# A change to a kernel

A Trainium2 kernel in raw Bass. Each change is traced through the code before it is run; then its result is given, and at the end why.

## The inputs

The reference program's inputs, by name, type and shape:

~~~text
L0_attn_x: float32 [2, 1024, 256]
L0_attn_Wq: float32 [256, 256]
L0_attn_Wk: float32 [64, 256]
L0_attn_Wv: float32 [64, 256]
L0_attn_memory: float32 [64, 64]
L0_attn_memory_norm: float32 [64, 1]
L0_attn_memory_weight: float32 [1]
L0_ffn_router_w: float32 [32, 256]
L0_ffn_w_gate: float32 [32, 128, 256]
L0_ffn_w_up: float32 [32, 128, 256]
L0_ffn_w_down: float32 [32, 256, 128]
L1_attn_wq: float32 [256, 256]
L1_attn_wk: float32 [256, 256]
L1_attn_wv: float32 [256, 256]
L1_attn_wo: float32 [256, 256]
L1_attn_fq1_w: float32 [16, 16]
L1_attn_fq1_b: float32 [16]
L1_attn_fq2_w: float32 [16, 16]
L1_attn_fq2_b: float32 [16]
L1_attn_fk1_w: float32 [16, 16]
L1_attn_fk1_b: float32 [16]
L1_attn_fk2_w: float32 [16, 16]
L1_attn_fk2_b: float32 [16]
L1_attn_norm_w: float32 [16]
L1_ffn_w_gate: float32 [1024, 256]
L1_ffn_w_up: float32 [1024, 256]
L1_ffn_w_down: float32 [256, 1024]
~~~

## The kernel

This version passes the check below. Parts that the changes do not touch are left out, as marked.

~~~python
from collections import namedtuple
from contextlib import ExitStack
import concourse.bass as bass
from concourse import mybir
F32 = mybir.dt.float32
BF16 = mybir.dt.bfloat16
I32 = mybir.dt.int32
U32 = mybir.dt.uint32
ALU = mybir.AluOpType
ACT = mybir.ActivationFunctionType
AX = mybir.AxisListType
P = 128
EPS = 1e-5
BATCH, SEQ, D = 2, 1024, 256
TOKENS = BATCH * SEQ
TILES = TOKENS // P
KD = D // P
NQ, NKV, DH = 4, 8, 8
HEADS = BATCH * NKV
DKV = NKV * DH
SM_SCALE = DH ** -0.5
PIECES = 3
PROD_ROWS = PIECES * PIECES * DH
STACK = 96
HALF = 512
# ... lines 26 to 31 left out
def wait(engine, sem, value):
    if not isinstance(value, int) or value > 0:
        engine.wait_ge(sem, value)
def wait_own(pool, passed, sem, value):
    wait(pool, sem, value)
    if not isinstance(value, int):
        pool.sem_inc(passed, 1)
class Chain:
    def __init__(self, engine, sem, base=0):
        self.engine, self.sem, self.base, self.n = engine, sem, base, 0
    def link(self, instruction):
# ... lines 43 to 49 stand in the diff
        bn = ctx.enter_context(nc.sbuf_tensor(f"{tag}_bn", [P, TILES, 6], F32))
# ... lines 51 to 62 stand in the diff
                last.then_inc(var_ready, 1)
                dve.wait_ge(var_ready, 1)
                dve.tensor_scalar(sd[:, :, 0], g.mean_var[:, :, 1], EPS, None, ALU.add).then_inc(var_ready, 1)
                dve.wait_ge(sqrt_done, 1)
                dve.reciprocal(y[:, :, 0], sd[:, :, 1]).then_inc(rstd_done, 1)
                dve.wait_ge(rstd_done, 1)
                dve.tensor_tensor(y[:, :, 1], y[:, :, 0], y[:, :, 0], ALU.mult).then_inc(rstd_done, 1)
                dve.wait_ge(rstd_done, 2)
                dve.tensor_tensor(y[:, :, 2], y[:, :, 1], sd[:, :, 0], ALU.mult).then_inc(rstd_done, 1)
                dve.wait_ge(rstd_done, 3)
                dve.tensor_scalar(y[:, :, 3], y[:, :, 2], -0.5, 1.5, ALU.mult, ALU.add).then_inc(rstd_done, 1)
                dve.wait_ge(rstd_done, 4)
                dve.tensor_tensor(g.rstd[:, :], y[:, :, 3], y[:, :, 0], ALU.mult).then_inc(rstd_done, 1)
            @block.scalar
# ... lines 77 to 106 stand in the diff
        sb = lambda name, shape, dt: ctx.enter_context(nc.sbuf_tensor(name, shape, dt))
        sem = lambda name: ctx.enter_context(nc.semaphore(name))
        bank = [ctx.enter_context(nc.psum_tensor(f"prj{i}", [P, HALF], F32)) for i in range(8)]
        xn = sb("xn", [P, CHUNK_TILES, D], F32)
        xt = sb("xt", [P, KD, HALF], F32)
        qp = sb("qp", [P, KD, PIECES, HALF], BF16)
        kp = sb("kp", [DKV, PIECES, HALF], BF16)
# ... lines 114 to 118 left out
        sigma = sb("sigma", [P, KD, HALF], F32)
        rden = sb("rden", [P, CHUNK_TILES * NQ], F32)
        wden = sb("wden", [P, CHUNK_TILES, KD, 2], F32)
# ... lines 122 to 128 stand in the diff
        def chunks(engine, body):
            body(0, True)
            with engine.Fori(1, CHUNKS - 1) as n:
                body(n, True)
            body(CHUNKS - 1, False)
        def part(c):
            return (slice(0, DKV), kp[:, :, :]) if c == 2 else (slice(0, P), qp[:, c, :, :])
        with nc.Block() as block:
            @block.vector
            def _(dve):
                def normalise(n):
                    wait(dve, s.xt_ps, 2 * n)
                    wait(dve, s.xn_stored, 16 * n)
                    for t in range(CHUNK_TILES):
                        dve.tensor_scalar(xn[:, t, :], g.acc[:, bass.ds(n * 4 + t, 1), :],
# ... lines 144 to 152 left out
                def elu(n, c):
                    own = Chain(dve, s.dve_own, LINKS * n + 2 + 4 * c)
                    dve.wait_ge(s.th_ready, (2 * n + c + 1) * 2)
                    wait(dve, s.mem_ps, n)
# ... lines 157 to 161 left out
                    dve.scalar_tensor_tensor(out=sigma[:, c, :], in0=bank[2 + c][:, :], scalar=0.0, in1=res,
                                             op0=ALU.max, op1=ALU.add).then_inc(s.sigma_ready, 1)
                def memory_part(n):
                    dve.wait_ge(s.mem_ps, n + 1)
                    dve.reciprocal(rden[:, :], bank[5][:, 0:CHUNK_TILES * NQ]).then_inc(s.rden_ready, 1)
                    dve.wait_ge(s.rden_ready, 2 * n + 1)
                    dve.tensor_scalar(wden[:].rearrange("p t c g -> p (t c g)"), rden[:, :], g.w[:, 0:1], None,
                                      ALU.mult).then_inc(s.rden_ready, 1)
                    dve.wait_ge(s.rden_ready, 2 * n + 2)
                    wait(dve, s.acc_added, n)
                    for c in range(KD):
                        dve.tensor_tensor(amem[:, :, c, :, :],
                                          bank[6 + c][:, :].rearrange("p (t g e) -> p t g e", t=CHUNK_TILES, g=2),
                                          wden[:, :, c, :].unsqueeze(3).to_broadcast([P, CHUNK_TILES, 2, DKV]),
                                          ALU.mult).then_inc(s.amem_ready, 1)
# ... lines 177 to 187 left out
                own = Chain(dve, s.dve_own)
# ... lines 189 to 192 left out
                memory_part(CHUNKS - 1)
            @block.scalar
            def _(act):
                def keep_rows(n):
                    wait(act, s.vr_ps, n)
                    for k in range(KD):
                        act.wait_ge(s.xt_ps, 2 * n + k + 1)
                        act.activation(xt[:, k, :], bank[k][:, :], ACT.Copy).then_inc(s.xt_ready, 1)
                def body(n, more):
                    wait(act, s.stored, STORES * n)
                    for c in range(3):
                        rows, pieces = part(c)
                        act.wait_ge(s.q_ps, 3 * n + c + 1)
                        first = act.activation(pieces[:, 0, :], bank[2 + c][rows, :], ACT.Copy)
                        if c < 2:
                            first = act.activation(qneg[:, c, :], bank[2 + c][:, :], ACT.Relu, scale=-1.0)
                        first.then_inc(s.piece0, 1)
                    for c in range(3):
# ... lines 211 to 214 left out
                    for c in range(KD):
                        wait(act, s.sigma_ready, 2 * n)
                        act.activation(th[:, c, :], qneg[:, c, :], ACT.Tanh, scale=-0.5).then_inc(s.th_ready, 1)
                        act.activation(ex[:, c, :], qneg[:, c, :], ACT.Exp, scale=-1.0).then_inc(s.th_ready, 1)
                    act.wait_ge(s.vr_ps, n + 1)
                    vr = bank[5][:, :].rearrange("p (t c) -> p t c", t=CHUNK_TILES)
                    act.activation(g.vp[:, bass.ds(n * 4, 4), :], vr[:, :, 0:DKV], ACT.Copy, scale=g.w[:, 1:2])
                    act.activation(g.logits[:, bass.ds(n * 4, 4), :], vr[:, :, DKV:DKV + 32],
# ... lines 223 to 225 left out
                act.activation(gate[:, 0:1], g.mw[:], ACT.Exp, scale=-1.0).then_inc(s.gate_exp, 1)
# ... lines 227 to 230 left out
            def _(pe):
                def turn(n):
                    pe.wait_ge(s.xn_ready, 4 * n + 4)
                    wait(pe, s.xt_ready, 2 * n)
                    for k in range(KD):
                        for t in range(CHUNK_TILES):
                            last = pe.transpose(bank[k][:, t * P:(t + 1) * P], xn[:, t, k * P:(k + 1) * P], g.ident[:])
                        last.then_inc(s.xt_ps, 1)
                def project_qk(n, c):
                    w = g.wk if c == 2 else g.wq
                    cols = slice(0, DKV) if c == 2 else slice(c * P, (c + 1) * P)
                    rows, _ = part(c)
                    if c < 2:
                        wait(pe, s.sigma_ready, 2 * n - 1 + c)
# ... lines 245 to 250 left out
                def project_vr(n):
                    wait(pe, s.rden_ready, 2 * n)
                    for t in range(CHUNK_TILES):
                        for k in range(KD):
                            last = pe.matmul(bank[5][:, t * P:(t + 1) * P], xt[:, k, t * P:(t + 1) * P], g.wvr[:, k, :],
                                             start=(k == 0), stop=(k == KD - 1))
                    last.then_inc(s.vr_ps, 1)
                def memory(n):
                    pe.wait_ge(s.sigma_ready, 2 * n + 2)
                    wait(pe, s.amem_ready, 2 * n)
                    pe.wait_ge(s.vr_read, n + 1)
                    for c in range(KD):
                        for t in range(CHUNK_TILES):
                            pe.matmul(bank[6 + c][:, t * P:(t + 1) * P], sigma[:, c, t * P:(t + 1) * P], g.mem[:],
                                      start=True, stop=True)
                    for t in range(CHUNK_TILES):
                        for c in range(KD):
                            o = (t * KD + c) * 2
                            last = pe.matmul(bank[5][:, o:o + 2], sigma[:, c, t * P:(t + 1) * P], g.memn[:],
                                             start=True, stop=True)
                    last.then_inc(s.mem_ps, 1)
# ... lines 272 to 278 left out
                    if more:
                        turn(n + 1)
                turn(0)
                chunks(pe, body)
# ... lines 283 to 297 stand in the diff
                    rows = g.acc[:, bass.ds(n * 4, 4), :]
                    pool.tensor_tensor(rows, rows, amem[:].rearrange("p t c g e -> p t (c g e)"),
                                       ALU.add).then_inc(s.acc_added, 1)
                def body(n, more):
                    for c in range(3):
                        rows, pieces = part(c)
                        wait_own(pool, g.passed, s.piece1, 3 * n + c + 1)
                        pool.tensor_tensor(pieces[:, 2, :], rest[rows, c, :], pieces[:, 1, :],
                                           ALU.subtract).then_inc(s.piece2, 1)
                    if not isinstance(n, int) or n > 0:
                        add_memory(n - 1)
                chunks(pool, body)
                add_memory(CHUNKS - 1)
            @block.sync
            def _(sp):
                def body(n, more):
                    sp.wait_ge(s.xn_ready, 4 * n + 4)
                    sp.dma_start(a.xn_rows[:, bass.ds(n * 4, 4), :], xn[:]).then_inc(s.xn_stored, 16)
                    for c in range(KD):
                        sp.wait_ge(s.piece2, 3 * n + c + 1)
                        for p in range(PIECES):
                            for q in range(2):
                                dst = a.q_pieces[p, bass.ds(n, 1), :, 2 * c + q, :]
                                sp.dma_start(dst.rearrange("x r s -> (x r) s"),
                                             qp[q * DKV:(q + 1) * DKV, c, p, :]).then_inc(s.stored, 16)
                    sp.wait_ge(s.piece2, 3 * n + 3)
                    dst = a.k_pieces[:, bass.ds(n, 1), :, :]
                    sp.dma_start(dst.rearrange("p x r s -> (x r) p s"), kp[:]).then_inc(s.stored, 16)
                chunks(sp, body)
                sp.wait_ge(s.xn_stored, 4 * 16)
                sp.wait_ge(s.stored, 4 * STORES)
def attention(nc, g, a, b, beside):
    heads = NKV
    units = 2 * heads
    pairs = heads // 2
    STEPS = SEQ // P
    MAXES = 2 * NQ * CHUNK_TILES
    with nc.cleanup_on_exit(), ExitStack() as ctx:
        sb = lambda name, shape, dt: ctx.enter_context(nc.sbuf_tensor(f"{name}_b{b}", shape, dt))
        sem = lambda name: nc.alloc_semaphore(f"{name}_b{b}")
# ... lines 338 to 342 left out
        q_stack, k_max, k_st, v_stack = g.q_stack, g.k_max, g.k_st, g.v_stack
# ... lines 344 to 346 left out
        m_pieces = [sb(f"m_pieces{i}", [NQ * CHUNK_TILES, PIECES, P], BF16) for i in range(2)]
        m_rest = sb("m_rest", [NQ * CHUNK_TILES, P], F32)
        o_sb = [sb(f"o_sb{i}", [P, HALF], F32) for i in range(2)]
        out = [sb(f"out{i}", [P, CHUNK_TILES, NQ, DH], F32) for i in range(4)]
        rsum = sb("rsum", [P, CHUNK_TILES, NQ], F32)
        q_loaded = [sem(f"q_loaded{i}") for i in range(4)]
        km_loaded = [sem(f"km_loaded{i}") for i in range(2)]
        kt_loaded = [sem(f"kt_loaded{i}") for i in range(2)]
        m_loaded = [sem(f"m_loaded{i}") for i in range(2)]
        names = ("st_done exp_done mx_done max_read negm_done mt_done mt_read m_pieces_ready pv_done "
                 "o_copied ot_done norm_done v_ready m_own rsum_done joined")
        s = named(names, lambda n: sem("a_" + n))
        def each_pair(engine, body):
            body(0)
            with engine.Fori(1, pairs - 1) as j:
# ... lines 362 to 365 left out
        with nc.Block() as block:
            @block.sync
            def _(sp):
                def load_q_unit(buf, half, head):
                    src = a.q_pieces_by_head[:, 2 * b + half, bass.ds(head, 1), :, :]
                    for copy in range(PIECES):
                        rows = slice(copy * PIECES * DH, (copy + 1) * PIECES * DH)
                        sp.dma_start(q_stack[buf][rows, :, :].rearrange("r q s -> r (q s)"),
                                     src.rearrange("p x d c -> p (x d) c")).then_inc(q_loaded[buf], 16)
                def load_k(stack, sem, head):
                    for p in range(PIECES):
                        rows = slice(p * PIECES * DH, (p + 1) * PIECES * DH)
                        for half in range(2):
                            src = a.k_pieces_by_head[p, 2 * b + half, bass.ds(head, 1), :, :]
                            sp.dma_start(stack[rows, half * HALF:(half + 1) * HALF],
                                         src.to_broadcast([PIECES, DH, HALF])).then_inc(sem, 16)
                load_k(k_max[0], km_loaded[0], 0)
                load_q_unit(0, 0, 0)
                load_q_unit(1, 1, 0)
                load_k(k_st[0], kt_loaded[0], 0)
                load_k(k_max[1], km_loaded[1], 1)
                load_q_unit(2, 0, 1)
                def body(j):
                    for k in range(4):
# ... lines 390 to 393 left out
                        if k % 2 == 0 and after(j, w, k, 2):
                            wait(sp, s.st_done, 2 * STEPS * w)
                            load_k(k_st[(k // 2 + 1) % 2], kt_loaded[(k // 2 + 1) % 2], 2 * j + k // 2 + 1)
                            if after(j, w, k, 4):
                                sp.wait_ge(s.mx_done, MAXES * (w + 2))
                                load_k(k_max[k // 2], km_loaded[k // 2], 2 * j + k // 2 + 2)
                        if after(j, w, k, 1):
                            send_max((k + 1) % 4, (k + 1) % 2, w + 1)
                def send_max(buf, par, w):
                    sp.wait_ge(s.m_pieces_ready, w + 1)
                    for p in range(PIECES):
                        row = q_stack[buf][PROD_ROWS + p:PROD_ROWS + p + 1, :, :]
# ... lines 406 to 433 left out
            def _(pe):
                def max_scores(buf, w, j2, m):
                    tile, half = m // 2, m % 2
                    if m == 0:
                        pe.wait_ge(q_loaded[buf], 16 * PIECES * (j2 + 1))
                        pe.wait_ge(km_loaded[buf // 2], 32 * PIECES * (j2 + 1))
# ... lines 440 to 448 left out
                def turn_max(par, w, ahead):
# ... lines 450 to 452 left out
                    pe.transpose(m_bank[0:NQ * CHUNK_TILES, 0:P], neg_max[par][:, :], g.ident[:]).then_inc(s.mt_done, 1)
                def scores(k, w, j, n, pair, between=None):
                    wait(pe, s.exp_done, 2 * STEPS * w + 2 * n + pair - 1)
                    if n == 0 and pair == 0:
                        pe.wait_ge(m_loaded[k % 2], 16 * PIECES * (2 * j + k // 2 + 1))
                        pe.wait_ge(kt_loaded[k // 2], 32 * PIECES * (j + 1))
# ... lines 459 to 513 left out
            def _(act):
                def copy_outputs(par, w):
                    act.wait_ge(s.pv_done, STEPS * (w + 1))
                    wait(act, s.ot_done, w - 1)
                    act.activation(o_sb[par][:, :], o_bank[:, :], ACT.Copy).then_inc(s.o_copied, 1)
                def body(j):
                    for k in range(4):
                        w = 4 * j + k
                        for n in range(STEPS):
                            for pair in range(2):
                                act.wait_ge(s.st_done, 2 * STEPS * w + 2 * n + pair + 1)
                                wait(act, s.pv_done, STEPS * w + n - 1)
                                act.activation(probs[n % 2][:, 2 * pair:2 * pair + 2, :], st_bank[pair][:, :, :],
                                               ACT.Exp, scale=SM_SCALE).then_inc(s.exp_done, 1)
                            if n == 0 and not (isinstance(j, int) and j == 0 and k == 0):
                                copy_outputs((k + 1) % 2, w - 1)
                each_pair(act, body)
                copy_outputs((units - 1) % 2, units - 1)
            @block.vector
            def _(dve):
# ... lines 534 to 543 left out
                def split_max(par, w, sent, links):
                    own = Chain(dve, s.m_own, links)
                    dve.wait_ge(s.mt_done, w + 1)
                    wait(dve, m_loaded[par], 16 * PIECES * sent)
# ... lines 548 to 553 left out
                def normalise(w, k):
                    dve.wait_ge(s.ot_done, w + 1)
                    turned = t_bank[:, :].rearrange("p (t q c) -> p t q c", t=CHUNK_TILES, q=NQ)
                    dve.reciprocal(rsum[:, :, :], turned[:, :, :, DH]).then_inc(s.rsum_done, 1)
# ... lines 558 to 584 left out
EXPERTS, TOP_K, INNER = 32, 4, 128
ROW_TILES = TOKENS * TOP_K // P + EXPERTS
def dispatch(nc, g, a):
    with ExitStack() as ctx:
        sb = lambda name, shape, dt=F32: ctx.enter_context(nc.sbuf_tensor(name, shape, dt))
        sem = lambda name: ctx.enter_context(nc.semaphore(name))
# ... lines 591 to 600 left out
        before = sb("before", [P, P])
# ... lines 602 to 613 left out
        s = named(names, lambda n: sem("d_" + n))
        with nc.Block() as block:
            @block.gpsimd
            def _(pool):
                pool.memset(zeros[:], 0.0).then_inc(s.consts, 1)
                pool.iota(lane[:], [[1, EXPERTS]], base=0, channel_multiplier=0,
                          allow_small_or_imprecise_dtypes=True).then_inc(s.consts, 1)
                pool.iota(tile_no[:], [[1, ROW_TILES]], base=0, channel_multiplier=0,
                          allow_small_or_imprecise_dtypes=True).then_inc(s.consts, 1)
                pool.iota(g.row_no[:], [[P, TILES]], base=0, channel_multiplier=1,
                          allow_small_or_imprecise_dtypes=True).then_inc(s.consts, 1)
                pool.memset(ones[:], 1.0).then_inc(s.consts, 1)
                pool.wait_ge(s.consts, 5)
                pool.affine_select(out=before[:], in_=ones[:], compare_op=ALU.is_gt, fill=0.0, base=0,
                                   pattern=[[1, P]], channel_multiplier=-1).then_inc(s.consts, 1)
            @block.sync
            def _(sp):
                sp.wait_ge(s.consts, 1)
                sp.dma_start(a.slot_row.rearrange("(j p) o -> j (p o)", p=P), zeros[:]).then_inc(s.table_zeroed, 16)
                sp.wait_ge(s.table_zeroed, 16)
            @block.scalar
            def _(act):
                act.wait_ge(s.less_ready, 1)
                act.activation(power[:], less[:], ACT.Exp).then_inc(s.power_ready, 1)
            @block.tensor
            def _(pe):
                pe.wait_ge(s.mask_ready, 1)
                pe.wait_ge(s.consts, 6)
                flat = mask[:].rearrange("p t e -> p (t e)")
                pe.matmul(prefix[:].rearrange("p t e -> p (t e)"), before[:], flat, start=True, stop=True).then_inc(s.counted, 1)
                pe.matmul(total[:].rearrange("p t e -> p (t e)"), ones[:], flat, start=True, stop=True).then_inc(s.counted, 1)
            @block.vector
            def _(dve):
# ... lines 647 to 657 left out
                for k in range(TOP_K):
                    own.link(dve.tensor_tensor(chosen[:, k, :, :], lane[:].unsqueeze(1).to_broadcast([P, TILES, EXPERTS]),
                                               at[:, k, :].unsqueeze(2).to_broadcast([P, TILES, EXPERTS]), ALU.is_equal))
# ... lines 661 to 675 left out
                own.link(dve.tensor_tensor_scan(start[:, 2, :], ones[:, 0:EXPERTS], start[:, 1, :], 0.0, ALU.mult, ALU.add))
# ... lines 677 to 679 left out
                own.link(dve.tensor_tensor(slot_of[:], slot_of[:], start[:, 4:5, :].to_broadcast([P, TILES, EXPERTS]), ALU.add))
# ... lines 681 to 685 left out
                own.link(dve.tensor_tensor(ended[:], tile_no[:].unsqueeze(2).to_broadcast([P, ROW_TILES, EXPERTS]),
                                           start[:, 2:3, :].to_broadcast([P, ROW_TILES, EXPERTS]), ALU.is_ge))
                own.link(dve.tensor_reduce(expert_f[:, 0, :], ended[:], AX.X, ALU.add))
                own.link(dve.tensor_scalar(g.tile_expert[:], expert_f[:, 0, :], float(EXPERTS - 1), None, ALU.min))
class NumberSlots:
    def __init__(self, nc, g, a, ctx):
# ... lines 692 to 694 left out
        self.now_ready = ctx.enter_context(nc.semaphore("now_ready"))
        self.scattered = ctx.enter_context(nc.semaphore("scattered"))
    def head(self, pool, head):
        g, a = self.g, self.a
        for u in range(TILES // NKV):
# ... lines 700 to 702 left out
                pool.tensor_copy(self.slots_now[k][:], g.slot[:, k, bass.ds(t, 1)]).then_inc(self.now_ready, 1)
            pool.tensor_copy(self.row_now[:, 0:1], g.row_no[:, bass.ds(t, 1)]).then_inc(self.now_ready, 1)
            wait_own(pool, g.passed, self.now_ready, (t + 1) * (TOP_K + 1))
# ... lines 706 to 711 stand in the diff
    def __init__(self, nc, g, a, ctx):
        self.g, self.a = g, a
        sb = lambda name, shape, dt=F32: ctx.enter_context(nc.sbuf_tensor(name, shape, dt))
        sem = lambda name: ctx.enter_context(nc.semaphore(name))
        self.slots_now = [sb(f"c_slots{i}", [P, 1], I32) for i in range(TOP_K)]
        self.part = [sb(f"part{i}", [P, D]) for i in range(TOP_K)]
        self.slot_at, self.weighted, self.added = sem("c_slot_at"), sem("c_weighted"), sem("c_added")
        self.gathered = [sem(f"c_gathered{i}") for i in range(TOP_K)]
    def head(self, pool, head):
        g, a = self.g, self.a
        for u in range(TILES // NKV):
# ... lines 723 to 730 left out
            row = g.acc[:, bass.ds(t, 1), :].rearrange("p x c -> p (x c)")
# ... lines 732 to 742 left out
def read_table(nc, g, a):
    with ExitStack() as ctx:
        rows_back = ctx.enter_context(nc.sbuf_tensor("rows_back", [ROW_TILES, P], F32))
        turned = ctx.enter_context(nc.psum_tensor("turned", [P, ROW_TILES], F32))
        table_back, table_turned = ctx.enter_context(nc.semaphore("table_back")), ctx.enter_context(nc.semaphore("table_turned"))
        with nc.Block() as block:
            @block.sync
            def _(sp):
                sp.dma_start(rows_back[:], a.slot_row.rearrange("(j p) o -> j (p o)", p=P)).then_inc(table_back, 16)
            @block.tensor
            def _(pe):
                pe.wait_ge(table_back, 16)
                pe.transpose(turned[:, :], rows_back[:], g.ident[0:ROW_TILES, 0:ROW_TILES]).then_inc(table_turned, 1)
            @block.vector
            def _(dve):
                dve.wait_ge(table_turned, 1)
                dve.tensor_copy(g.tile_rows[:], turned[:]).then_inc(table_turned, 1)
def experts(nc, g, a):
    STAGES = 4
    with ExitStack() as ctx:
        sb = lambda name, shape, dt=F32: ctx.enter_context(nc.sbuf_tensor(name, shape, dt))
        sem = lambda name: ctx.enter_context(nc.semaphore(name))
# ... lines 765 to 775 left out
        s = named(names, lambda n: sem("e_" + n))
        gathered = [sem(f"e_gathered{i}") for i in range(4)]
        stored = [sem(f"e_stored{i}") for i in range(4)]
        def tiles(engine, body, lag):
            for n in range(4):
                body(0, n, n)
            with engine.Fori(1, ROW_TILES // 4) as j:
# ... lines 783 to 786 left out
        with nc.Block() as block:
            @block.gpsimd
            def _(pool):
                def body(j, n, u):
                    wait_own(pool, g.passed, s.xt_turned, n - 3)
                    pool.tensor_copy(rows_now[u][:], g.tile_rows[:, bass.ds(n, 1)]).then_inc(s.rows_at, 1)
                    wait_own(pool, g.passed, s.rows_at, n + 1)
                    pool.indirect_dma_start(rows[u][:], None, a.xn_flat,
                                            bass.IndirectOffsetOnAxis(rows_now[u][:], 0)).then_inc(gathered[u], 16)
# ... lines 796 to 802 stand in the diff
                                          "clamped to the last one")
                def body(j, n, u):
                    whole = not isinstance(n, int)
# ... lines 806 to 808 left out
                    if whole or n < ROW_TILES:
                        pe.wait_ge(gathered[u], 16 * (j + 1))
                        wait(pe, s.xt_ready, n - 1)
                        for k in range(KD):
                            last = pe.transpose(xt_ps[u % 2][:, k * P:(k + 1) * P], rows[u][:, k * P:(k + 1) * P], g.ident[:])
                        last.then_inc(s.xt_turned, 1)
                    if gate_tile:
# ... lines 816 to 818 left out
                        for k in range(KD):
                            last = pe.matmul(gu_ps[(u - 1) % 2][:, :], xt[(u - 1) % 2][:, k, :],
                                             g.wgu[:, bass.ds(gate_expert, 1), k, :].rearrange("p x c -> p (x c)"),
                                             start=(k == 0), stop=(k == KD - 1))
                        last.then_inc(s.gu_done, 1)
                    if whole or 0 <= n - 2 < ROW_TILES:
# ... lines 825 to 827 left out
                        pe.transpose(ht_ps[u % 2][:, :], h[u % 2][:, :], g.ident[:]).then_inc(s.h_turned, 1)
                    if down_tile:
# ... lines 830 to 832 left out
                        pe.matmul(y_ps[(u - 3) % 2][:, :], ht[(u - 3) % 2][:, :],
                                  g.wd[:, bass.ds(down_expert, 1), :].rearrange("p x c -> p (x c)"),
# ... lines 835 to 837 left out
            def _(act):
                def body(j, n, u):
                    whole = not isinstance(n, int)
                    if whole or n < ROW_TILES:
                        act.wait_ge(s.xt_turned, n + 1)
                        wait(act, s.gu_done, n - 1)
                        act.activation(xt[u % 2][:].rearrange("p k c -> p (k c)"), xt_ps[u % 2][:, :],
                                       ACT.Copy).then_inc(s.xt_ready, 1)
                    if whole or 0 <= n - 1 < ROW_TILES:
                        m = n - 1
                        act.wait_ge(s.gu_done, m + 1)
                        wait(act, s.h_ready, m - 1)
                        act.activation(silu[(u - 1) % 2][:], gu_ps[(u - 1) % 2][:, 0:INNER], ACT.Silu).then_inc(s.silu_done, 1)
                    if whole or 0 <= n - 2 < ROW_TILES:
                        m = n - 2
                        act.wait_ge(s.h_turned, m + 1)
                        wait(act, s.y_done, m - 1)
                        act.activation(ht[u % 2][:], ht_ps[u % 2][:, :], ACT.Copy).then_inc(s.ht_ready, 1)
                tiles(act, body, 2)
            @block.vector
            def _(dve):
                def body(j, n, u):
                    whole = not isinstance(n, int)
                    if whole or 0 <= n - 1 < ROW_TILES:
                        m = n - 1
                        dve.wait_ge(s.silu_done, m + 1)
                        wait(dve, s.h_turned, m - 1)
                        dve.tensor_tensor(h[(u - 1) % 2][:], gu_ps[(u - 1) % 2][:, INNER:2 * INNER],
                                          silu[(u - 1) % 2][:], ALU.mult).then_inc(s.h_ready, 1)
                    if whole or 0 <= n - 3 < ROW_TILES:
                        m = n - 3
                        dve.wait_ge(s.y_done, m + 1)
                        wait(dve, stored[(u - 3) % 4], 16 * (j if u == 3 else j - 1))
                        dve.tensor_copy(y[(u - 3) % 4][:], y_ps[(u - 3) % 2][:, :]).then_inc(s.y_ready, 1)
                tiles(dve, body, 3)
            @block.sync
            def _(sp):
                def body(j, n, u):
                    sp.wait_ge(s.y_ready, n + 1)
                    sp.dma_start(a.expert_out_tiles[:, bass.ds(n, 1), :].rearrange("p x c -> p (x c)"),
                                 y[u][:]).then_inc(stored[u], 16)
                tiles(sp, body, 0)
                for u in range(4):
                    sp.wait_ge(stored[u], 16 * (ROW_TILES // 4))
HEADS1, DK1 = 16, 16
GROUP = 4
GROUPS = HEADS1 // GROUP
PER_TILE = P // DK1
# ... lines 886 to 888 left out
def second_weights(sp, g, a, first_loaded, loaded):
    for dst, src in ((g.wqkv1, a.wqkv1), (g.feat, a.feat), (g.fbias, a.fbias)):
        sp.dma_start(dst[:], src).then_inc(first_loaded, 16)
    for dst, src in ((g.nw, a.nw), (g.wo1, a.wo1), (g.wg1, a.wg1), (g.wu1, a.wu1), (g.wd1, a.wd1)):
        sp.dma_start(dst[:], src).then_inc(loaded, 16)
    sp.wait_ge(first_loaded, 16 * 3)
def second_masks(pool, g, zeroed, cut):
# ... lines 896 to 901 left out
    pool.affine_select(out=g.causal[:], in_=g.causal[:], compare_op=ALU.is_ge, fill=0.0, base=0,
                       pattern=[[1, P]], channel_multiplier=-1).then_inc(cut, 1)
    pool.affine_select(out=g.same_head[:], in_=g.same_head[:], compare_op=ALU.is_ge, fill=0.0, base=0,
                       pattern=[[-DK1, PER_TILE]], channel_multiplier=1).then_inc(cut, 1)
    pool.wait_ge(cut, 2)
    pool.affine_select(out=g.same_head[:], in_=g.same_head[:], compare_op=ALU.is_ge, fill=0.0,
                       base=DK1 - 1, pattern=[[DK1, PER_TILE]], channel_multiplier=-1).then_inc(cut, 1)
    pool.affine_select(out=g.kv_mask[:], in_=g.kv_mask[:], compare_op=ALU.is_ge, fill=0.0, base=0,
                       pattern=[[-DK1, PER_TILE], [0, DK1]], channel_multiplier=1).then_inc(cut, 1)
    pool.wait_ge(cut, 4)
    pool.affine_select(out=g.kv_mask[:], in_=g.kv_mask[:], compare_op=ALU.is_ge, fill=0.0,
                       base=DK1 - 1, pattern=[[DK1, PER_TILE], [0, DK1]],
                       channel_multiplier=-1).then_inc(cut, 1)
    pool.affine_select(out=g.mean32[:], in_=g.mean32[:], compare_op=ALU.is_ge, fill=0.0, base=0,
                       pattern=[[-32, GROUP], [0, 32]], channel_multiplier=1).then_inc(cut, 1)
    pool.wait_ge(cut, 6)
    pool.affine_select(out=g.mean32[:], in_=g.mean32[:], compare_op=ALU.is_ge, fill=0.0,
                       base=31, pattern=[[32, GROUP], [0, 32]], channel_multiplier=-1).then_inc(cut, 1)
def project_second(nc, g, a):
    CHUNKS = TOKENS // HALF
    with ExitStack() as ctx:
        sb = lambda name, shape, dt=F32: ctx.enter_context(nc.sbuf_tensor(name, shape, dt))
        sem = lambda name: ctx.enter_context(nc.semaphore(name))
# ... lines 925 to 932 left out
        s = named(names, lambda n: sem("ps_" + n))
# ... lines 934 to 1060 left out
            def _(pool):
                def body(n, more):
                    wait_own(pool, g.passed, s.xt_ready, 2 * n + 2)
                    pool.tensor_copy(g.xt_all[:, :, bass.ds(n * HALF, HALF)], xt[:]).then_inc(s.xt_kept, 1)
                    wait_own(pool, g.passed, s.feat_ready, 4 * n + 4)
                    pool.tensor_copy(g.k_all[:, :, bass.ds(n * HALF, HALF)], kf[:]).then_inc(s.kf_kept, 1)
                chunks(pool, body)
def linear_attention(nc, g, a, loaded, loads):
    PAIRS = TILES // 2
    PER_BATCH = TILES // BATCH
    with ExitStack() as ctx:
        sb = lambda name, shape, dt=F32: ctx.enter_context(nc.sbuf_tensor(name, shape, dt))
        sem = lambda name: ctx.enter_context(nc.semaphore(name))
# ... lines 1074 to 1088 left out
        s = named(names, lambda n: sem("l_" + n))
# ... lines 1090 to 1094 left out
        with nc.Block() as block:
            @block.sync
            def _(sp):
                sp.wait_ge(loaded, loads)
            @block.tensor
            def _(pe):
# ... lines 1101 to 1152 left out
                pe.wait_ge(loaded, loads)
# ... lines 1154 to 1158 left out
            def _(act):
                def body(p, first, last):
                    for u in range(2):
                        t = 2 * p + u
                        act.wait_ge(s.o_half, 2 * t + 2)
                        wait(act, s.msq_ps, t)
                        act.activation(sq[:], o_bank[:, :], ACT.Square).then_inc(s.sq_ready, 1)
                        if not first:
                            act.wait_ge(s.wo_ps, t - 1)
                        act.activation(o_sb[u][:], o_bank[:, :], ACT.Copy).then_inc(s.o_taken, 1)
                        act.wait_ge(s.msq_ps, t + 1)
                        if u == 0 and not first:
                            act.wait_ge(s.on_ready, t)
                        act.activation(rs[:, u, :], msq_bank[:, :], ACT.Ln, bias=g.eps[:]).then_inc(s.ln_ready, 1)
                    act.wait_ge(s.ln_ready, 2 * p + 2)
                    act.activation(rs[:], rs[:], ACT.Exp, scale=-0.5).then_inc(s.rs_ready, 1)
                act.wait_ge(loaded, loads)
                pairs(act, body)
            @block.vector
            def _(dve):
# ... lines 1179 to 1220 left out
                dve.wait_ge(loaded, loads)
# ... lines 1222 to 1261 left out
def feed_forward(nc, g, a):
    with ExitStack() as ctx:
        sb = lambda name, shape, dt=F32: ctx.enter_context(nc.sbuf_tensor(name, shape, dt))
        sem = lambda name: ctx.enter_context(nc.semaphore(name))
# ... lines 1266 to 1271 left out
        s = named(names, lambda n: sem("f_" + n))
        T = HID_TILES
        with nc.Block() as block:
            @block.tensor
            def _(pe):
# ... lines 1277 to 1302 left out
                with pe.Fori(1, TOKENS // HALF) as n:
                    body(n)
            @block.scalar
            def _(act):
                def body(n):
                    for i in range(T):
                        act.wait_ge(s.gate_done, T * n + i + 1)
                        wait(act, s.h_ready, T * n + i - 1)
                        act.activation(silu[i % 2][:], gate[i % 2][:, :], ACT.Silu).then_inc(s.silu_done, 1)
                body(0)
                with act.Fori(1, TOKENS // HALF) as n:
                    body(n)
            @block.vector
            def _(dve):
                def body(n):
                    for i in range(T):
                        dve.wait_ge(s.silu_done, T * n + i + 1)
                        dve.wait_ge(s.up_done, T * n + i + 1)
                        if i > 1:
                            dve.wait_ge(s.down_step, (T - 1) * n + i - 1)
                        dve.tensor_tensor(h[i % 2][:], up[i % 2][:, :], silu[i % 2][:], ALU.mult).then_inc(s.h_ready, 1)
                    for t in range(CHUNK_TILES):
                        dve.wait_ge(s.down_done, 4 * n + t + 1)
                        row = g.acc[:, bass.ds(n * 4 + t, 1), :].rearrange("p x c -> p (x c)")
                        dve.tensor_tensor(row, row, down[t][:, 0:D], ALU.add).then_inc(s.acc_done, 1)
                body(0)
                with dve.Fori(1, TOKENS // HALF) as n:
                    body(n)
            @block.sync
            def _(sp):
                with sp.Fori(0, TOKENS // HALF) as n:
                    sp.wait_ge(s.acc_done, 4 * n + 4)
                    sp.dma_start(a.out[:, bass.ds(n * 4, 4), :], g.acc[:, bass.ds(n * 4, 4), :]).then_inc(s.stored, 16)
                sp.wait_ge(s.stored, 16 * (TOKENS // HALF))
def build(nc, a):
    g = Buffers()
    with ExitStack() as ctx:
        def sb(name, shape, dt=F32, scope=ctx):
            return scope.enter_context(nc.sbuf_tensor(name, shape, dt))
        g.passed = ctx.enter_context(nc.semaphore("pool_passed"))
        g.experts_loaded = ctx.enter_context(nc.semaphore("experts_loaded"))
        g.acc = sb("acc", [P, TILES, D])
        g.ident = sb("ident", [P, P])
        g.mean_var = sb("mean_var", [P, TILES, 2])
        g.rstd = sb("rstd", [P, TILES])
        with ExitStack() as first:
            g.wq = sb("wq", [P, KD, D], scope=first)
            g.wk = sb("wk", [P, KD, DKV], scope=first)
            g.wvr = sb("wvr", [P, KD, P], scope=first)
            g.mem = sb("mem", [P, P], scope=first)
            g.memn = sb("memn", [P, 2], scope=first)
            g.mw = sb("mw", [P, 1], scope=first)
            g.w = sb("w", [P, 2], scope=first)
            g.vp = sb("vp", [P, TILES, DKV], scope=first)
            g.q_stack = [sb(f"q_stack{i}", [STACK, NQ, HALF], BF16, scope=first) for i in range(4)]
            g.k_max = [sb(f"k_max{i}", [STACK, SEQ], BF16, scope=first) for i in range(2)]
            g.k_st = [sb(f"k_st{i}", [STACK, SEQ], BF16, scope=first) for i in range(2)]
            g.v_stack = [sb(f"v_stack{i}", [P, SEQ // P, 32], scope=first) for i in range(2)]
            g.row_no = sb("row_no", [P, TILES], scope=first)
            g.logits = sb("logits", [P, TILES, EXPERTS], scope=first)
            g.weight = sb("weight", [P, TILES, TOP_K], scope=first)
            g.slot = sb("slot", [P, TOP_K, TILES], I32, scope=first)
            g.tile_expert = sb("tile_expert", [P, ROW_TILES], I32, scope=first)
            g.tile_rows = sb("tile_rows", [P, ROW_TILES], I32, scope=first)
# ... lines 1367 to 1374 stand in the diff
                    attention(nc, g, a, 0, NumberSlots(nc, g, a, beside))
                read_table(nc, g, a)
                experts(nc, g, a)
            with ExitStack() as beside:
                attention(nc, g, a, 1, AddExperts(nc, g, a, beside))
# ... lines 1380 to 1393 left out
        first_loaded = ctx.enter_context(nc.semaphore("l1_first_loaded"))
        loaded = ctx.enter_context(nc.semaphore("l1_loaded"))
        zeroed = ctx.enter_context(nc.semaphore("l1_zeroed"))
        cut = ctx.enter_context(nc.semaphore("l1_cut"))
        def second_inputs(block):
            @block.sync
            def _(sp):
                second_weights(sp, g, a, first_loaded, loaded)
            @block.gpsimd
            def _(pool):
                second_masks(pool, g, zeroed, cut)
        layernorm_statistics(nc, g, "ln1", second_inputs)
        with ExitStack() as features:
# ... lines 1407 to 1413 left out
def kernel(**inputs):
# ... lines 1415 to 1429 left out
    wv_router = np.concatenate([x["L0_attn_Wv"], x["L0_ffn_router_w"], np.zeros((P - DKV - EXPERTS, D), np.float32)])
# ... lines 1431 to 1433 left out
    host = {
        "x": x["L0_attn_x"].reshape(TILES, P, D).transpose(1, 0, 2),
        "wq": by_rows(x["L0_attn_Wq"]),
        "wk": by_rows(x["L0_attn_Wk"]),
        "wvr": by_rows(wv_router),
        "mem": blocks(x["L0_attn_memory"], 2),
        "memn": blocks(x["L0_attn_memory_norm"], 2),
        "mw": np.broadcast_to(x["L0_attn_memory_weight"], (P, 1)),
        "wgu": gate_up.transpose(2, 0, 1).reshape(KD, P, EXPERTS, 2 * INNER).transpose(1, 2, 0, 3),
        "wd": x["L0_ffn_w_down"].transpose(2, 0, 1),
        "wqkv1": by_rows(np.concatenate([x["L1_attn_wq"], x["L1_attn_wk"], x["L1_attn_wv"]])),
        "feat": np.stack([blocks(w.T, PER_TILE) for w in features], axis=1),
        "fbias": np.stack([np.tile(b, PER_TILE) for b in biases], axis=1),
# ... lines 1447 to 1456 left out
    a.x, a.wq, a.wk, a.wvr, a.mem, a.memn, a.mw = (i[n] for n in ("x", "wq", "wk", "wvr", "mem", "memn", "mw"))
    a.wgu, a.wd, a.wqkv1, a.feat, a.fbias, a.nw = (i[n] for n in ("wgu", "wd", "wqkv1", "feat", "fbias", "nw"))
    a.wo1, a.wg1, a.wu1, a.wd1 = (i[n] for n in ("wo1", "wg1", "wu1", "wd1"))
    q_pieces = nc.dram_tensor("q_pieces", [PIECES, TOKENS // HALF, DKV, NQ, HALF], BF16).ap()
    k_pieces = nc.dram_tensor("k_pieces", [PIECES, TOKENS // HALF, DKV, HALF], BF16).ap()
    a.q_pieces, a.k_pieces = q_pieces, k_pieces
# ... lines 1463 to 1474 left out
~~~

## The check

Each version is built for the chip and then run in the instruction-level simulator with its race detector on. The run must end, and the outputs must be finite and agree with the reference within bounds. A version can fail by a data race, a semaphore race, a deadlock, NaN or inf, wrong values, a read of memory that it has not written, or a refusal by the build. The simulator fills memory that was never written with NaN and refuses most reads of bytes that still belong to an earlier tile. The race detector takes semaphore waits and drains, with what follows from them, as order. Queue order serves between TensorE's matmuls and transposes, except in the row-tile case below; on another engine it does not order a compute instruction's write after an earlier compute instruction's read, whatever the distance. It also counts as data races, when nothing orders them, two engines on one PSUM bank and 32-partition quadrant, reads included; two matmuls from different row tiles of one tiling mode into one bank and quadrant; and two Pool instructions in which different Q7 cores both read or both write the same 16 partitions, the cores being counted from each operand's start partition. A wait on an engine's compute instruction covers its earlier compute instructions. Most reads of SBUF or PSUM bytes last written under another tensor's name are refused, padding included.

## Change 1, to the kernel above

~~~diff
--- before.py
+++ after.py
@@ -43,7 +43,7 @@
         self.n += 1
         instruction.then_inc(self.sem, 1)
         self.engine.wait_ge(self.sem, self.base + self.n)
-def layernorm_statistics(nc, g, tag, beside=None):
+def layernorm_statistics(nc, g, tag, beside, rows_loaded=None):
     with ExitStack() as ctx:
         sem = lambda name: ctx.enter_context(nc.semaphore(f"{tag}_{name}"))
         stats_done, var_ready, sqrt_done, rstd_done = sem("stats"), sem("var"), sem("sqrt"), sem("rstd")
@@ -51,12 +51,15 @@
         sd = ctx.enter_context(nc.sbuf_tensor(f"{tag}_sd", [P, TILES, 2], F32))
         y = ctx.enter_context(nc.sbuf_tensor(f"{tag}_y", [P, TILES, 4], F32))
         with nc.Block() as block:
-            if beside:
-                beside(block)
+            beside(block)
             @block.vector
             def _(dve):
-                with dve.Fori(0, TILES) as t:
-                    dve.bn_stats(bn[:, bass.ds(t, 1), :], g.acc[:, bass.ds(t, 1), :]).then_inc(stats_done, 1)
+                with dve.Fori(0, 4) as quarter:
+                    if rows_loaded:
+                        dve.wait_ge(rows_loaded, 16 * quarter + 16)
+                    for u in range(TILES // 4):
+                        t = quarter * (TILES // 4) + u
+                        dve.bn_stats(bn[:, bass.ds(t, 1), :], g.acc[:, bass.ds(t, 1), :]).then_inc(stats_done, 1)
                 dve.wait_ge(stats_done, TILES)
                 for t in range(TILES):
                     last = dve.bn_aggr(g.mean_var[:, t, :], bn[:, t, :])
@@ -77,30 +80,30 @@
             def _(act):
                 act.wait_ge(var_ready, 2)
                 act.activation(sd[:, :, 1], sd[:, :, 0], ACT.Sqrt).then_inc(sqrt_done, 1)
-def load_inputs(nc, g, a):
-    with ExitStack() as ctx:
-        sem = lambda name: ctx.enter_context(nc.semaphore(name))
-        x_loaded, w_loaded, ident_zeroed = sem("x_loaded"), sem("w_loaded"), sem("ident_zeroed")
-        with nc.Block() as block:
-            @block.sync
-            def _(sp):
-                for b in range(4):
-                    sp.dma_start(g.acc[:, 4 * b:4 * b + 4, :], a.x[:, 4 * b:4 * b + 4, :]).then_inc(x_loaded, 16)
-                sp.wait_ge(x_loaded, 64)
-            @block.scalar
-            def _(act):
-                loads = ((g.wq, a.wq), (g.wk, a.wk), (g.wvr, a.wvr), (g.mem, a.mem), (g.memn, a.memn), (g.mw, a.mw))
-                for dst, src in loads:
-                    act.dma_start(dst[:], src).then_inc(w_loaded, 16)
-                act.dma_start(g.wgu[:], a.wgu).then_inc(g.experts_loaded, 16)
-                act.dma_start(g.wd[:], a.wd).then_inc(g.experts_loaded, 16)
-                act.wait_ge(w_loaded, 16 * len(loads))
-            @block.gpsimd
-            def _(pool):
-                pool.memset(g.ident[:], 0.0).then_inc(ident_zeroed, 1)
-                pool.wait_ge(ident_zeroed, 1)
-                pool.affine_select(out=g.ident[:], in_=g.ident[:], compare_op=ALU.not_equal, fill=1.0, base=0,
-                                   pattern=[[-1, P]], channel_multiplier=1).then_inc(ident_zeroed, 1)
+def load_inputs(nc, g, a, block, x_loaded, w_loaded, set_up):
+    @block.sync
+    def _(sp):
+        for q in range(4):
+            sp.dma_start(g.acc[:, 4 * q:4 * q + 4, :], a.x[:, 4 * q:4 * q + 4, :]).then_inc(x_loaded, 16)
+        loads = ((g.mw, a.mw), (g.wq, a.wq), (g.wk, a.wk), (g.wvr, a.wvr), (g.mem, a.mem), (g.memn, a.memn))
+        for dst, src in loads:
+            sp.dma_start(dst[:], src).then_inc(w_loaded, 16)
+        sp.wait_ge(w_loaded, 16 * len(loads))
+    @block.gpsimd
+    def _(pool):
+        pool.memset(g.ident[:], 0.0).then_inc(set_up, 1)
+        pool.wait_ge(set_up, 1)
+        pool.affine_select(out=g.ident[:], in_=g.ident[:], compare_op=ALU.not_equal, fill=1.0, base=0,
+                           pattern=[[-1, P]], channel_multiplier=1).then_inc(set_up, 1)
+        for stack in g.q_stack + g.k_max:
+            pool.memset(stack[:], 0.0).then_inc(set_up, 1)
+        for stack in g.k_st:
+            pool.memset(stack[:], 1.0).then_inc(set_up, 1)
+        for stack in g.v_stack:
+            pool.memset(stack[:], 0.0).then_inc(set_up, 1)
+        pool.wait_ge(set_up, 12)
+        for stack in g.v_stack:
+            pool.memset(stack[:, :, DH:DH + 1], 1.0).then_inc(set_up, 1)
 def project(nc, g, a):
     CHUNKS = TOKENS // HALF
     with ExitStack() as ctx:
@@ -122,7 +125,7 @@
         amem = sb("amem", [P, CHUNK_TILES, KD, 2, DKV], F32)
         gate = sb("gate", [P, 2], F32)
         names = ("gate_exp gate_ready xn_ready xt_ps xt_ready q_ps vr_ps piece0 rest1 piece1 piece2 vr_read "
-                 "th_ready sigma_ready mem_ps rden_ready amem_ready acc_added dve_own stored xn_stored stacks_set")
+                 "th_ready sigma_ready mem_ps rden_ready amem_ready acc_added dve_own stored xn_stored")
         s = named(names, lambda n: sem("p_" + n))
         STORES = 16 * (KD * PIECES * 2 + 1)
         LINKS = 4 * KD
@@ -283,15 +286,6 @@
                 memory(CHUNKS - 1)
             @block.gpsimd
             def _(pool):
-                for stack in g.q_stack + g.k_max:
-                    pool.memset(stack[:], 0.0).then_inc(s.stacks_set, 1)
-                for stack in g.k_st:
-                    pool.memset(stack[:], 1.0).then_inc(s.stacks_set, 1)
-                for stack in g.v_stack:
-                    pool.memset(stack[:], 0.0).then_inc(s.stacks_set, 1)
-                pool.wait_ge(s.stacks_set, 10)
-                for stack in g.v_stack:
-                    pool.memset(stack[:, :, DH:DH + 1], 1.0).then_inc(s.stacks_set, 1)
                 def add_memory(n):
                     wait_own(pool, g.passed, s.xn_ready, 4 * n + 4)
                     wait_own(pool, g.passed, s.amem_ready, 2 * n + 2)
@@ -706,6 +700,10 @@
             for k in range(TOP_K):
                 pool.indirect_dma_start(a.slot_row, bass.IndirectOffsetOnAxis(self.slots_now[k][:], 0),
                                         self.row_now[:, 0:1], None).then_inc(self.scattered, 16)
+                if k % 2:
+                    expert = 2 * t + k // 2
+                    pool.dma_start(g.wgu[:, bass.ds(expert, 1), :, :], a.wgu[:, bass.ds(expert, 1), :, :]).then_inc(g.experts_loaded, 16)
+                    pool.dma_start(g.wd[:, bass.ds(expert, 1), :], a.wd[:, bass.ds(expert, 1), :]).then_inc(g.experts_loaded, 16)
     def end(self, pool):
         pool.wait_ge(self.scattered, 16 * TOP_K * TILES)
 class AddExperts:
@@ -796,7 +794,7 @@
                 tiles(pool, body, 0)
             @block.tensor
             def _(pe):
-                pe.wait_ge(g.experts_loaded, 32)
+                pe.wait_ge(g.experts_loaded, 32 * EXPERTS)
                 def expert_of(m):
                     return nc.values_load(g.tile_expert[0:1, bass.ds(m, 1)], engines=[mybir.EngineType.PE], min_val=0,
                                           max_val=EXPERTS - 1, skip_runtime_bounds_check_because="a count of experts, "
@@ -1367,8 +1365,9 @@
             with ExitStack() as weights:
                 g.wgu = sb("wgu", [P, EXPERTS, KD, 2 * INNER], scope=weights)
                 g.wd = sb("wd", [P, EXPERTS, D], scope=weights)
-                load_inputs(nc, g, a)
-                layernorm_statistics(nc, g, "ln0")
+                x_loaded, w_loaded, set_up = (ctx.enter_context(nc.semaphore(n)) for n in ("x_loaded", "w_loaded", "set_up"))
+                layernorm_statistics(nc, g, "ln0", lambda block: load_inputs(nc, g, a, block, x_loaded, w_loaded, set_up),
+                                     x_loaded)
                 project(nc, g, a)
                 dispatch(nc, g, a)
                 with ExitStack() as beside:
~~~

### Trace

1. Hunks in the diff's order.
 - `layernorm_statistics` takes a required `beside` and an optional `rows_loaded`.
 - The statistics loop becomes four trips of four tiles over `g.acc` and `bn`. Each trip has a wait on `rows_loaded` at `16 * quarter + 16`.
 - `load_inputs` no longer has its own Block. It adds sync and gpsimd parts to the caller's block. The six small weight loads move from ACT to SP, and the wgu/wd loads are gone. `ident_zeroed` becomes `set_up`, which also counts the stack memsets.
 - `project` drops `stacks_set` and its ten plus two memsets.
 - `NumberSlots.head` adds per-expert Pool DMAs into `g.wgu` and `g.wd`, counted on `g.experts_loaded`.
 - `experts` waits for `32 * EXPERTS`.
 - `build` creates three semaphores in `ctx` and passes a lambda and `x_loaded`.

2. Signature. Both calls give `beside`: ln0 a lambda, ln1 `second_inputs`. ln1 leaves `rows_loaded` as None, so its loop carries no wait. The ln0 block gets sync and gpsimd from the lambda, and vector and scalar from the function. No engine appears twice.

3. Tile indices. `t = quarter * 4 + u` gives 0..3 on trip 0, 8..11 on trip 2 and 12..15 on trip 3. All 16 `bn` slots are written and `stats_done` reaches 16, which `dve.wait_ge(stats_done, TILES)` needs. Each `bn_stats` writes its own slot, so no overwrite arises.

4. Ordering of `g.acc`. Formerly the loads ended with `sp.wait_ge(x_loaded, 64)` in an earlier Block, so all rows had landed before any statistic. Now SP issues four DMAs in a row with no wait between them:
 `sp.dma_start(g.acc[:, 4 * q:4 * q + 4, :], ...).then_inc(x_loaded, 16)`
 The vector queue reads under `dve.wait_ge(rows_loaded, 16 * quarter + 16)`, that is 16, 32, 48, 64. Does 16 mean quarter 0 has landed?

5. Values on trip 0. Four DMAs of [128, 4, 256] fp32 may be in flight together, each adding up to 16. The final total is 64. The value 16 can come from DMA 0 alone. It can also come from 12 engines of DMA 0 and 4 of DMA 1, or from DMA 1 alone. The Trainium skill's DMA page says that completion on an HWDGE queue is not FIFO per issuing engine. It also says that two DMAs in flight sharing one semaphore let a wait for 16·(k+1) pass before DMA k has landed, and it asks for one semaphore per in-flight slot. The common SP queue therefore gives no order.

6. Trips 1 to 3. Wait 32 can be met by any two of the four DMAs, and wait 48 by any three. Only wait 64 needs all of them. Nothing makes SP hold back: no wait stands between the four `dma_start` calls, and the six following loads count on `w_loaded`. So three of the four waits can be met by different increments. `bn_stats` on tiles 0..3 then has no firm edge from the write of tiles 0..3. This is a real fault on every build of this version, since the structure, not the timing, admits it.

7. Does the rest of the printed code use such partial waits? `gathered[u]`, `stored[u]`, `q_loaded[buf]` and `km_loaded[i]` are split per slot. `xn_stored` is waited at 16n before `xn` is rewritten, and the next store needs the later `xn_ready`. At most one of those stores is therefore open. `s.stored` is waited at whole multiples before the next chunk's stores can begin. The new wait is of another kind from these.

8. Weight loads on SP. There are six DMAs on `w_loaded`, and `sp.wait_ge(w_loaded, 96)` is the full total. This closes.

9. `x_loaded` at the block's end. DVE's last wait is for 64, which is the total, so all rows have landed before the vector part finishes and before `project` reads `g.acc`.

10. `set_up` counts. The ident memset gives 1, and `pool.wait_ge(set_up, 1)` precedes every other increment, so only that memset can meet it. The affine_select gives 2, four q_stack and two k_max give 8, two k_st give 10, and two v_stack give 12. `pool.wait_ge(set_up, 12)` is the exact sum before the ones column of `v_stack` is rewritten. The buffers are entered in `first` before the call. No other printed wait names `stacks_set`.

11. ident readers. `turn` in `project` comes after the ln0 block. The old code likewise relied on its Block's end for the last affine_select. The memsets are one-operand Pool writes to SBUF, which is legal.

12. Expert loads. For each t, k = 1 gives expert 2t and k = 3 gives 2t + 1. t = 0 gives 0 and 1, t = 7 gives 14 and 15, and t = 15 gives 30 and 31. All 32 experts are covered once, provided t runs over 0..15. The line forming t is left out, but `(t + 1) * (TOP_K + 1)` and 16 scatters per k fit that. Shapes agree on both sides: [P, 1, KD, 256] for wgu and [P, 1, 256] for wd, fp32 to fp32.

13. Count for the experts. 64 DMAs of 16 give 1024, and `pe.wait_ge(g.experts_loaded, 32 * EXPERTS)` is 1024. This is the total, so no partial meeting is possible. Only TensorE reads the two weights in the printed lines, after that wait. `end` waits for `scattered` only, but these destinations stay allocated through `experts` in the `weights` scope.

14. Do the new Pool DMAs upset the index buffers? They neither read nor write `slots_now` or `row_now`, so no overlap arises. They are SWDGE and only take time. Space does not grow, since wgu and wd were already live in that scope, and only semaphores are added (a net two).

15. Weighing. Pool setup, weight counts and expert loading close. The intermediate waits on `x_loaded` do not: 16, 32 and 48 can be met by increments of different DMAs. The same defect leaves `bn_stats` reads unordered with the writes of `g.acc`, so a data race report is the second reading. The first thing met should be the ambiguous semaphore wait in the ln0 block. A pass would be possible only if the detector treated same-queue DMA increments as ordered. The forecast is a semaphore race.

Verdict before the run: it fails with a semaphore race (chance of passing: 9 in 100).

### Result

The version failed with a semaphore race.

~~~text
SemaphoreRace: DVE (I-15253) waits for semaphore $102 x_loaded >= 16, which can be met by SP (I-52) (incremented it to 16) and also by SP (I-55) (incremented it to 64): on hardware the wait may pass after either.
~~~

## Trying a fix

Steps 5 and 6 found it: DVE's I-15253 waits for `x_loaded` ($102) at 16, met by SP's I-52 or I-55. Each quarter needs its own count; four semaphores, picked by a Python loop, keep the loads in flight together, which a wait between the `dma_start` calls would not.

~~~diff
--- before.py
+++ after.py
@@ -55,7 +55,7 @@
             @block.vector
             def _(dve):
-                with dve.Fori(0, 4) as quarter:
+                for quarter in range(4):
                     if rows_loaded:
-                        dve.wait_ge(rows_loaded, 16 * quarter + 16)
+                        dve.wait_ge(rows_loaded[quarter], 16)
                     for u in range(TILES // 4):
                         t = quarter * (TILES // 4) + u
@@ -85,5 +85,5 @@
     def _(sp):
         for q in range(4):
-            sp.dma_start(g.acc[:, 4 * q:4 * q + 4, :], a.x[:, 4 * q:4 * q + 4, :]).then_inc(x_loaded, 16)
+            sp.dma_start(g.acc[:, 4 * q:4 * q + 4, :], a.x[:, 4 * q:4 * q + 4, :]).then_inc(x_loaded[q], 16)
         loads = ((g.mw, a.mw), (g.wq, a.wq), (g.wk, a.wk), (g.wvr, a.wvr), (g.mem, a.mem), (g.memn, a.memn))
         for dst, src in loads:
@@ -1366,5 +1366,6 @@
                 g.wgu = sb("wgu", [P, EXPERTS, KD, 2 * INNER], scope=weights)
                 g.wd = sb("wd", [P, EXPERTS, D], scope=weights)
-                x_loaded, w_loaded, set_up = (ctx.enter_context(nc.semaphore(n)) for n in ("x_loaded", "w_loaded", "set_up"))
+                x_loaded = [ctx.enter_context(nc.semaphore(f"x_loaded{q}")) for q in range(4)]
+                w_loaded, set_up = (ctx.enter_context(nc.semaphore(n)) for n in ("w_loaded", "set_up"))
                 layernorm_statistics(nc, g, "ln0", lambda block: load_inputs(nc, g, a, block, x_loaded, w_loaded, set_up),
                                      x_loaded)
~~~

Each `x_loaded[q]` is raised by one DMA only, so 16 means that its quarter has landed, and DVE passes all four before its part ends. `bn_stats` still adds up to 16. The patch takes three more semaphores, which should fit. The larger risk is a second fault behind this early one, in the expert loads issued from Pool beside `attention`, whose surrounding lines are partly left out. Chance of passing: 80 in 100.

The patched version passed the check.

The pass confirms that four semaphores remove the message; the patched version was not run on a chip. This cures the fault: each wait for 16 now counts one load in full, and the four loads still stand in flight together. The run-time loop is given up, now unrolled in `ln1` too, and three more semaphores are used. The forecast's fear of a second fault in the expert loads did not come true under the check.

## Why change 1 failed

The rule is that of the Trainium skill's DMA page, named in step 5. An increment that a wait does not count is safe if it is ordered after the wait or after the increments counted; the other loads' were neither. Before the change, the full-total `sp.wait_ge(x_loaded, 64)` in an earlier Block protected these reads. A chip could be harmed as well: that page reports stale partitions on trn2.

The trace in hindsight. The forecast was right, and steps 4 to 6 decided it.

Step 14's "a net two" holds only for the semaphores alive while `project` runs: three now stay open in `ctx`, and `stacks_set` is gone. As a count of the semaphores that the diff creates it is false. The diff removes four (`x_loaded`, `w_loaded`, `ident_zeroed`, `stacks_set`) and creates three (`x_loaded`, `w_loaded`, `set_up`), a net loss of one.

Step 12 rested on the left-out line that forms `t`.

To carry over. When a full-total DMA wait is split into partial waits so that compute can start early, check that every increment which a wait does not count is ordered after that wait or after the increments it counts. One semaphore for each load in flight, waited at its full count, gives this.
